# A change to a kernel

A Trainium2 kernel in raw Bass. Each change is traced through the code before it is run; then its result is given, and at the end why.

## The kernel

This version passes the check below. Parts that the changes do not touch are left out, as marked.

~~~python
from contextlib import ExitStack
import concourse.bass as bass
from concourse import mybir
F32 = mybir.dt.float32
F32R = mybir.dt.float32r
BF16 = mybir.dt.bfloat16
I32 = mybir.dt.int32
U32 = mybir.dt.uint32
ALU = mybir.AluOpType
ACT = mybir.ActivationFunctionType
AX = mybir.AxisListType
P = 128
EPS = 1e-5
MASKED = -1e30
TAKEN = -3e38
def flamingo_two_layers(nc, x, ctx_2048, ctx_t, ctx_t_rev, g_xattn, g_ffn, lora_w, lora_bt, lora_biases,
                        ssm_kernel, ssm_d, w1, w2, w3, b1, b2, b3, wg, bg, head_halves, out):
    NB, S, DM = x.shape
    assert S == P and DM == 2 * P
    NH, HD = 16, DM // 16
    G = 4
    NG = NH // G
    NR = lora_biases.shape[0]
    NRT = NR // 2
    TOP = 8
    CH = ssm_d.shape[0]
    CD = P // CH
    L = DM
    NE, _, HF = w1.shape
    KF = HF // P
    NT = (2 * NB * S - NE) // P + NE
    SCALING = 2
    OH = 32
    sorted_x = nc.dram_tensor("sorted_x", [NT * P, DM], F32, kind="Internal").ap()
    sorted_y = nc.dram_tensor("sorted_y", [NT * P, DM], F32, kind="Internal").ap()
    kernels = nc.dram_tensor("kernels", [CH, P - 1 + L], F32, kind="Internal").ap()
    with ExitStack() as ctx:
        def sb(name, shape, dt=F32):
            return ctx.enter_context(nc.sbuf_tensor(name, shape, dt))
        def sem(name):
            return ctx.enter_context(nc.semaphore(name))
        X = sb("X", [P, NB, DM])
        HN = sb("HN", [P, NB, DM])
# ... lines 44 to 52 left out
        before = sb("before", [P, P], BF16)
# ... lines 54 to 60 left out
        stats = sb("stats", [P, NB, 6])
        mv = sb("mv", [P, NB, 2])
        ve = sb("ve", [P, NB])
        rstd = sb("rstd", [P, NB])
        minus_half = sb("minus_half", [P, NB])
        zeros = sb("zeros", [P, 2048])
        gl = sb("gl", [P, NB, NE])
        gmax = sb("gmax", [P, NB])
        gsum = sb("gsum", [P, NB])
        grec = sb("grec", [P, NB])
        top8 = sb("top8", [P, NB, 8])
        tidx = sb("tidx", [P, NB, 8], U32)
        tidf = sb("tidf", [P, NB, 8])
        wtok = sb("wtok", [P, NB, 2])
        pace = sb("pace", [P, 1])
        iota8 = sb("iota8", [P, NE], I32)
        iota8f = sb("iota8f", [P, NE])
        iota_rows = sb("iota_rows", [P, NE], I32)
        iota_rowsf = sb("iota_rowsf", [P, NE])
        iotat = sb("iotat", [P, 32], I32)
        iotatf = sb("iotatf", [P, 32])
        hot = sb("hot", [P, 2, NB, NE])
        chosen = sb("chosen", [P, NB, NE], BF16)
        over = sb("over", [P, NE, NE])
        tiles_of = sb("tiles_of", [P, NE])
        tiles_to = sb("tiles_to", [P, NE])
        onesr = sb("onesr", [P, NE])
        first_slot = sb("first_slot", [P, NE])
        rank = sb("rank", [P, NB, NE])
        slotf = sb("slotf", [P, NB, NE])
        pick = sb("pick", [P, 2, NB, NE])
        slot2f = sb("slot2f", [P, 2, NB])
        slot2 = sb("slot2", [P, 2, NB], I32)
        past = sb("past", [P, NT, NE])
        etf = sb("etf", [P, NT])
        et = sb("et", [P, NT], I32)
        tiles_to_i = sb("tiles_to_i", [P, NE], I32)
        s1h = sb("s1h", [P, 2, 2, HF], F32R)
        s1l = sb("s1l", [P, 2, 2, HF], F32R)
        s3h = sb("s3h", [P, 2, KF, DM], F32R)
        s3l = sb("s3l", [P, 2, KF, DM], F32R)
        HT = sb("HT", [P, NB, 2, P])
        with ExitStack() as room:
            def sa(name, shape, dt=F32):
                return room.enter_context(nc.sbuf_tensor(name, shape, dt))
            C = sa("C", [P, NB, DM])
            ct = [sa(f"ct{p}", [P, 2, P]) for p in range(2)]
            va = [sa(f"va{p}", [P, NH, OH]) for p in range(2)]
            xn = [sa(f"xn{p}", [P, DM]) for p in range(2)]
            qh = [[sa(f"qh{p}{o}", [P, 2, P]) for o in range(2)] for p in range(2)]
            pr = [sa(f"pr{p}", [P, G, P]) for p in range(2)]
            pt = [sa(f"pt{p}", [P, G, P]) for p in range(2)]
            rsum = sa("rsum", [P, NH])
            mx = sa("mx", [P, 2, G])
            os_ = sa("os", [P, NG, P])
            on = sa("on", [P, DM])
        s2h = sb("s2h", [P, 2, KF, HF], F32R)
        s2l = sb("s2l", [P, 2, KF, HF], F32R)
        with ExitStack() as room:
            def sl(name, shape, dt=F32):
                return room.enter_context(nc.sbuf_tensor(name, shape, dt))
            LW = sl("LW", [P, 2, NRT + NR + DM])
            LB = sl("LB", [NR, DM])
            sc = sl("sc", [P, NB, NR])
            sg = sl("sg", [P, NB, NRT])
            rep = sl("rep", [P, NB, NR])
            m8 = sl("m8", [P, NB, TOP])
            s8 = sl("s8", [P, NB])
            r8 = sl("r8", [P, NB])
# ... lines 130 to 132 left out
        with ExitStack() as room:
            def sc_(name, shape, dt=F32):
                return room.enter_context(nc.sbuf_tensor(name, shape, dt))
            kp = sc_("kp", [CH, P - 1 + L])
            dcol = sc_("dcol", [CH, 1])
            CT = sc_("CT", [P, 2, NB, P])
            QT = sc_("QT", [P, 2, NB, P])
# ... lines 140 to 142 left out
            YO = sc_("YO", [P, 2, NB, P])
# ... lines 144 to 154 left out
        bank = [ctx.enter_context(nc.psum_tensor(f"bank{i}", [P, 512], F32)) for i in range(8)]
# ... lines 156 to 164 left out
        loaded_w = [sem("loaded_w1"), sem("loaded_w2"), sem("loaded_w3")]
        cleared = sem("cleared")
        consts = sem("consts")
        pool_step = sem("pool_step")
        dve_step = sem("dve_step")
# ... lines 170 to 208 left out
        slots_done = sem("slots_done")
        plan_done = sem("plan_done")
        scattered = sem("scattered")
        loaded_xg = [sem("loaded_xg0"), sem("loaded_xg1")]
# ... lines 213 to 232 left out
        split_w = [sem("split_w1"), sem("split_w2"), sem("split_w3")]
# ... lines 234 to 236 left out
        CREDIT = 8
# ... lines 238 to 243 left out
        def of(s, n):
            assert s.name in ringed
            return n + CREDIT
        def give_credit(eng, sems):
            for s in sems:
                eng.sem_inc(s, CREDIT)
        GROUPS = NB * NG
        def run_groups(eng, step):
            for t in range(-NG, NG):
                step(t, t % (2 * NG), t // NG)
            with eng.Fori(0, (NB - 2) // 2) as i:
                for q in range(NG, 3 * NG):
                    step(i * 2 * NG + q, q % (2 * NG), i * 2 + q // NG)
            for t in range(GROUPS - NG, GROUPS + NG + 1):
                step(t, t % (2 * NG), t // NG)
        def within(t, n):
            return not isinstance(t, int) or 0 <= t < n
        FULL = 1
        PAIRS = (NT - 4) // 2
        def run_steps(eng, step):
            for t in range(-4, FULL):
                step(t, t % 2, t // 2)
            with eng.Fori(0, PAIRS) as i:
                for q in range(FULL, FULL + 2):
                    step(i * 2 + q, q % 2, i + q // 2)
            for t in range(FULL + 2 * PAIRS, NT + 1):
                step(t, t % 2, t // 2)
        def exists(t):
            return not isinstance(t, int) or 0 <= t < NT
        block = ctx.enter_context(nc.Block())
        def to_all(ap, n):
            return bass.AP(ap.tensor, ap.offset, [[0, P], [1, n]])
        N_SMALL = 7
        N_CLEAR = -(-NT * DM // 2048)
        @block.sync
        def _(sp):
# ... lines 280 to 288 left out
            with sp.Fori(0, NB // 2) as i:
                for p in range(2):
                    sp.wait_ge(scores_done, of(scores_done, i * 2 * NG + (p * NG - NG)))
                    src = ctx_t[bass.ds(2 * i + p, 1), :, :].rearrange("o (c p) s -> p (o c) s", p=P)
                    sp.dma_start(ct[p][:, :, :], src).then_inc(loaded_ct[p], 16)
            sp.dma_start(LW[:, :, :], lora_w.rearrange("(c p) n -> p c n", p=P)).then_inc(loaded_lora, 16)
            for b in range(NB):
                sp.dma_start(CT[:, :, b, :], ctx_t_rev[b].rearrange("(c p) s -> p c s", p=P)).then_inc(loaded_ctx_rev, 16)
            sp.wait_ge(consts, 1)
            sp.dma_start(kp[:, P - 1:P - 1 + L], ssm_kernel).then_inc(kernel_row, 16)
            sp.dma_start(dcol[:, :], ssm_d.rearrange("(h o) -> h o", o=1)).then_inc(kernel_row, 16)
            rows = sorted_x.rearrange("(t p) d -> p t d", p=P)
            for t in range(0, NT, 2048 // DM):
                n = min(2048 // DM, NT - t)
                sp.dma_start(rows[:, t:t + n, :], zeros[:, 0:n * DM].rearrange("p (t d) -> p t d", d=DM)).then_inc(cleared, 16)
            sp.dma_start(B1[:, :], to_all(b1, NE * HF)).then_inc(loaded_bias, 16)
# ... lines 305 to 308 left out
            with sp.Fori(0, CH // 2) as i:
                for p in range(2):
                    sp.wait_ge(conv_done, of(conv_done, i * 4 + (2 * p - 2)))
                    src = bass.AP(kernels.tensor, (2 * i + p) * (P - 1 + L), [[1, P], [1, L]])
                    sp.dma_start(us[p][:, :], src).then_inc(loaded_u[p], 16)
            sp.wait_ge(scattered, 16 * 2 * NB)
            def step(t, par, half):
                if exists(t + 4):
                    sp.wait_ge(x_turned, of(x_turned, t + 3))
                    sp.dma_start(xg[par][:, :], sorted_x[bass.ts(t + 4, P), :]).then_inc(loaded_xg[par], 16)
                if exists(t - 1):
                    sp.wait_ge(y_done, of(y_done, t))
                    sp.dma_start(sorted_y[bass.ts(t - 1, P), :], yt[1 - par][:, :]).then_inc(stored_y[1 - par], 16)
            run_steps(sp, step)
            for b in range(NB):
                sp.wait_ge(final_done, of(final_done, b + 1))
                sp.dma_start(out[b], X[:, b, :]).then_inc(stored_out[b % 2], 16)
            for p in range(2):
                sp.wait_ge(stored_out[p], 16 * NB // 2)
        @block.gpsimd
        def _(pool):
            give_credit(pool, by_pool)
            n_after = [0]
            def after(ins):
                n_after[0] += 1
                ins.then_inc(pool_step, 1)
                pool.wait_ge(pool_step, n_after[0])
            pool.memset(kp[:, :], 0.0)
            pool.memset(zeros[:, :], 0.0).then_inc(consts, 1)
            pool.memset(minus_half[:, :], -0.5)
            pool.memset(onesr[:, :], 1.0)
            pool.memset(ident[:, :], 0.0)
            pool.memset(identb[:, :], 0.0)
            pool.memset(causal[:, :, :], 0.0)
            pool.memset(ones[:, :], 1.0)
            for p in range(2):
                pool.memset(va[p][:, :, HD:OH], 0.0)
            after(pool.memset(before[:, :], 1.0))
            for p in range(2):
                pool.memset(va[p][:, :, HD:HD + 1], 1.0)
            pool.affine_select(out=ident[:, :], in_=ident[:, :], compare_op=ALU.not_equal, fill=1.0, base=0,
                               pattern=[[-1, P]], channel_multiplier=1)
            pool.affine_select(out=identb[:, :], in_=identb[:, :], compare_op=ALU.not_equal, fill=1.0, base=0,
                               pattern=[[-1, P]], channel_multiplier=1)
            pool.affine_select(out=causal[:, :, :], in_=causal[:, :, :], compare_op=ALU.is_ge, fill=MASKED, base=0,
                               pattern=[[0, G], [-1, P]], channel_multiplier=1)
            pool.affine_select(out=before[:, :], in_=before[:, :], compare_op=ALU.is_gt, fill=0.0, base=0,
                               pattern=[[1, P]], channel_multiplier=-1)
            pool.iota(iota8[:, :], pattern=[[1, NE]], base=0, channel_multiplier=0)
            pool.iota(iota_rows[:, :], pattern=[[P, NE]], base=0, channel_multiplier=0)
            pool.iota(iotat[:, :], pattern=[[1, 32]], base=0, channel_multiplier=0).then_inc(consts, 1)
            for raw, w, loaded in ((raw1, w1, loaded_w[0]), (raw2, w2, loaded_w[1]), (raw3, w3, loaded_w[2])):
                pool.dma_start(raw[:, :, :], w[0].rearrange("(c p) n -> p c n", p=P)).then_inc(loaded, 16)
            norms = [0]
            def inverse_deviation():
                norms[0] += 1
                pool.wait_ge(var_done, norms[0])
                pool.tensor_tensor(rstd[:, :], ve[:, :], minus_half[:, :], ALU.pow).then_inc(rstd_done, 1)
            inverse_deviation()
            parts = ((raw1, s1h, s1l, loaded_w[0], split_w[0]), (raw2, s2h, s2l, loaded_w[1], split_w[1]),
                     (raw3, s3h, s3l, loaded_w[2], split_w[2]))
            def split(e, k):
                raw, high, low, loaded, done = parts[k]
                pool.wait_ge(loaded, (e + 1) * 16)
                pool.tensor_scalar(high[:, e % 2, :, :], raw[:, :, :], 1.0, 1.0, ALU.mult, ALU.mult).then_inc(done, 1)
                pool.wait_ge(done, 2 * e + 1)
                pool.tensor_tensor(low[:, e % 2, :, :], raw[:, :, :], high[:, e % 2, :, :].bitcast(F32),
                                   ALU.subtract).then_inc(done, 1)
                if e + 1 < NE:
                    pool.wait_ge(done, 2 * e + 2)
                    pool.dma_start(raw[:, :, :], (w1, w2, w3)[k][e + 1].rearrange("(c p) n -> p c n", p=P)).then_inc(loaded, 16)
            def values(i, p):
                pool.wait_ge(pv_done, of(pv_done, i * 2 * NG + (p * NG - NG)))
                pool.wait_ge(loaded_c, 16)
                src = C[:, bass.ds(2 * i + p, 1), :].rearrange("p o (h d) -> p (o h) d", d=HD)
                pool.tensor_copy(va[p][:, :, 0:HD], src).then_inc(va_done, 1)
            for p in range(2):
                values(0, p)
            for e in range(2):
                split(e, 0)
                split(e, 2)
            with pool.Fori(1, NB // 2) as i:
                for p in range(2):
                    values(i, p)
            inverse_deviation()
            def products(i, p):
                pool.wait_ge(conv_done, of(conv_done, i * 4 + (2 * p - 2)))
                for c in range(2):
                    kk = CT[:, c, :, bass.ds((2 * i + p) * CD, CD)]
                    o = kv[p][:, c, :, :].rearrange("p b (i j) -> p b i j", j=CD)
                    shape = [P, NB, CD, CD]
                    pool.tensor_tensor(o, kk.unsqueeze(3).broadcast_to(shape), kk.unsqueeze(2).broadcast_to(shape),
                                       ALU.mult).then_inc(kv_done, 1)
            split(0, 1)
            pool.wait_ge(loaded_ctx_rev, 16 * NB)
# ... lines 404 to 413 left out
            for b in range(NB):
                for k in range(2):
                    pool.indirect_dma_start(out=sorted_x, out_offset=bass.IndirectOffsetOnAxis(ap=slot2[:, k, b:b + 1], axis=0),
                                            in_=HN[:, b, :], in_offset=None).then_inc(scattered, 16)
            pool.wait_ge(plan_done, 1)
            for e in range(2, NE):
                last = pool.value_load(tiles_to_i[0:1, e - 2:e - 1], min_val=1, max_val=NT)
                for k, passed in enumerate((l1_done, l2_done, l3_done)):
                    pool.wait_ge(passed, of(passed, last))
                    pool.tensor_tensor(pace[:, :], onesr[:, 0:1], onesr[:, 0:1], ALU.mult)
                    split(e, k)
            for p in range(2):
                pool.wait_ge(stored_y[p], 16 * ((NT + 1 - p) // 2))
            for b in range(NB):
                pool.wait_ge(final_done, of(final_done, b - 1))
                for k in range(2):
                    pool.indirect_dma_start(out=gy[b % 2][:, k, :], out_offset=None, in_=sorted_y,
                                            in_offset=bass.IndirectOffsetOnAxis(ap=slot2[:, k, b:b + 1], axis=0)
                                            ).then_inc(gathered[b % 2], 16)
        @block.tensor
        def _(pe):
            give_credit(pe, by_pe)
            TQ, TO, SB, PTB, OB = bank[0], bank[1], bank[2:4], bank[4:6], bank[6:8]
            pe.wait_ge(consts, 2)
            def step(t, n, b):
                p, r = n // NG, n % NG
                if r == 1 and within(b + 1, NB):
                    pe.wait_ge(xn_done, of(xn_done, b + 2))
                    pe.wait_ge(qh_done, of(qh_done, b * 2 + 2))
                    for c in range(2):
                        last = pe.transpose(TQ[:, c * P:(c + 1) * P], xn[1 - p][:, c * P:(c + 1) * P], ident[:, :])
                    last.then_inc(q_turned, 1)
                if within(t, GROUPS):
                    if r == 0:
                        pe.wait_ge(loaded_ct[p], 16 * (b // 2 + 1) if isinstance(b, int) else b * 8 + (16 - 8 * p))
                        pe.wait_ge(qh_done, of(qh_done, b * 2 + 2))
                    pe.wait_ge(shifted, of(shifted, t - 1))
                    o = SB[n % 2]
                    pe.matmul(o[:, :], identb[:, :], causal[:, :, :].rearrange("p g k -> p (g k)"), start=True, stop=False,
                              skip_group_check=True)
                    for j in range(G):
                        c, odd = j // 2, j % 2
                        last = pe.matmul(o[:, j * P:(j + 1) * P], qh[p][odd][32 * r:32 * r + 32, c, :],
                                         ct[p][32 * r:32 * r + 32, c, :], start=False, stop=(j == G - 1), skip_group_check=True)
                    last.then_inc(scores_done, 1)
                if within(t - 2, GROUPS):
                    pe.wait_ge(probs_done, of(probs_done, t - 1))
                    pe.wait_ge(pt_done, of(pt_done, t - 3))
                    for j in range(G):
                        last = pe.transpose(PTB[n % 2][:, j * P:(j + 1) * P], pr[n % 2][:, j, :], ident[:, :])
                    last.then_inc(p_turned, 1)
                if within(t - 3, GROUPS):
                    m = (n - 3) % (2 * NG)
                    pm, rm = m // NG, m % NG
                    if rm == 0:
                        pe.wait_ge(va_done, of(va_done, b + 1))
                        pe.wait_ge(os_done, of(os_done, b - 1))
                    pe.wait_ge(pt_done, of(pt_done, t - 2))
                    for j in range(G):
                        h = 8 * (j // 2) + 2 * rm + j % 2
                        last = pe.matmul(OB[pm][32 * j:32 * j + 32, rm * P:(rm + 1) * P], va[pm][:, h, :], pt[m % 2][:, j, :],
                                         start=True, stop=True, skip_group_check=True)
                    last.then_inc(pv_done, 1)
                if r == 3 and within(b - 1, NB):
                    pe.wait_ge(os_done, of(os_done, b))
                    pe.wait_ge(attn_done, of(attn_done, b - 1))
                    for k in range(NG):
                        last = pe.transpose(TO[:, k * P:(k + 1) * P], os_[:, k, :], ident[:, :])
                    last.then_inc(o_turned, 1)
            run_groups(pe, step)
            pairs = [0]
            def turn_norm(banks):
                first = 2 * pairs[0]
                for b in range(NB):
                    pe.wait_ge(normed, first + b + 1)
                    if b >= 4 and b % 2 == 0:
                        pe.wait_ge(ht_done, pairs[0] - 1)
                    for c in range(2):
                        last = pe.transpose(banks[(b // 2) % 2][:, (2 * (b % 2) + c) * P:(2 * (b % 2) + c + 1) * P],
                                            HN[:, b, c * P:(c + 1) * P], ident[:, :])
                    if b % 2:
                        pairs[0] += 1
                        last.then_inc(h_turned, 1)
# ... lines 497 to 500 left out
            NW = NRT + NR
# ... lines 502 to 509 left out
            for b in range(NB):
                o = bank[4 + b // 2][:, (b % 2) * DM:(b % 2 + 1) * DM]
                for c in range(2):
                    pe.matmul(o, HT[:, b, c, :], LW[:, c, NW:NW + DM], start=(b % 2 == 0 and c == 0), stop=False,
                              skip_group_check=True)
            for b in range(NB):
# ... lines 516 to 528 left out
            YB = bank[2:6]
            with pe.Fori(0, CH // 2) as i:
                for p in range(2):
                    pe.wait_ge(loaded_u[p], i * 16 + 16)
                    for c in range(2):
# ... lines 534 to 537 left out
                        rhs = kv[p][:, :, :, :].rearrange("p c b k -> p c (b k)")
                        if c == 0:
                            last = pe.matmul(o, us[p][:, 0:P], rhs[:, 0, :], start=True, stop=True)
                        else:
                            pe.matmul(o, us[p][:, P:2 * P], rhs[:, 0, :], start=True, stop=False)
                            last = pe.matmul(o, us[p][:, 0:P], rhs[:, 1, :], start=False, stop=True)
                        last.then_inc(conv_done, 1)
            pe.wait_ge(yo_done, 1)
            for b in range(NB):
                if b >= 4:
                    pe.wait_ge(x3_done, b - 3)
                for c in range(2):
                    last = pe.transpose(bank[b % 4][:, c * P:(c + 1) * P], YO[:, c, b, :], ident[:, :])
                last.then_inc(y_turned, 1)
            turn_norm(bank[4:6])
            for b in range(NB):
                if b % 2 == 0:
                    pe.wait_ge(ht_done, 8 + b // 2 + 1)
                for c in range(2):
                    last = pe.matmul(bank[6][:, b * NE:(b + 1) * NE], HT[:, b, c, :], wg_sb[:, c, :],
                                     start=(c == 0), stop=(c == 1), skip_group_check=True)
            last.then_inc(logits_done, 1)
            pe.wait_ge(chosen_done, 1)
            pe.matmul(bank[7][:, 0:NB * NE], before[:, :], chosen[:, :, :].rearrange("p b e -> p (b e)"), start=True,
                      stop=False, skip_group_check=True)
            for b in range(NB - 1):
                for b2 in range(b + 1, NB):
                    pe.matmul(bank[7][:, b2 * NE:(b2 + 1) * NE], ones[:, :], chosen[:, b, :],
                              start=False, stop=(b == NB - 2), skip_group_check=True)
            for b in range(NB):
                last = pe.matmul(bank[4][:, 0:NE], ones[:, :], chosen[:, b, :], start=(b == 0), stop=(b == NB - 1))
            last.then_inc(counted, 1)
            pe.wait_ge(plan_done, 1)
            def expert(t):
                return pe.value_load(et[0:1, bass.ds(t, 1)], min_val=0, max_val=NE - 1)
            def layer(e, k, o, high, low, w_high, w_low, n_k, done):
                pe.wait_ge(split_w[k], e * 2 + 2)
                for j in range(n_k):
                    for m, (a, w) in enumerate(((high, w_high), (high, w_low), (low, w_high))):
                        last = pe.matmul(o, a[:, j, :], w[:, bass.ds(e % 2, 1), j, :].rearrange("p o n -> p (o n)"),
                                         start=(j == 0 and m == 0), stop=(j == n_k - 1 and m == 2))
                last.then_inc(done, 1)
            def turn(o, src, n_k, done):
                for j in range(n_k):
                    last = pe.transpose(o[:, j * P:(j + 1) * P], src[:, j * P:(j + 1) * P], ident[:, :])
                last.then_inc(done, 1)
            def step(t, par, half):
                e = {ahead: expert(t + ahead) for ahead in (-1, 1, 2) if exists(t + ahead)}
                if exists(t - 1):
                    pe.wait_ge(h2h_done, of(h2h_done, t))
                    pe.wait_ge(h2l_done, of(h2l_done, t))
                    pe.wait_ge(y_done, of(y_done, t - 1))
                    layer(e[-1], 2, bank[5][:, 0:DM], h2h, h2l, s3h, s3l, KF, l3_done)
                if exists(t + 1):
                    pe.wait_ge(g1_done, of(g1_done, t + 2))
                    pe.wait_ge(h1l_done, of(h1l_done, t + 1))
                    turn(bank[1], a1[1 - par], KF, h1_turned)
                if exists(t):
                    pe.wait_ge(g2_done, of(g2_done, t + 1))
                    pe.wait_ge(h2l_done, of(h2l_done, t))
                    turn(bank[2], a2[par], KF, h2_turned)
                if exists(t + 2):
                    pe.wait_ge(xh_done, of(xh_done, t + 3))
                    pe.wait_ge(xl_done, of(xl_done, t + 3))
                    pe.wait_ge(a1_done, of(a1_done, t + 2))
                    layer(e[2], 0, bank[3][:, :], xh[par], xl[par], s1h, s1l, 2, l1_done)
                if exists(t + 3):
                    pe.wait_ge(loaded_xg[1 - par], 16 * (half + (par + 3) // 2 + 1))
                    pe.wait_ge(xl_done, of(xl_done, t + 3))
                    turn(bank[0], xg[1 - par], 2, x_turned)
                if exists(t + 1):
                    pe.wait_ge(h1h_done, of(h1h_done, t + 2))
                    pe.wait_ge(h1l_done, of(h1l_done, t + 2))
                    pe.wait_ge(a2_done, of(a2_done, t + 1))
                    layer(e[1], 1, bank[4][:, :], h1h, h1l, s2h, s2l, KF, l2_done)
            run_steps(pe, step)
        @block.scalar
        def _(act):
            give_credit(act, by_act)
            act.wait_ge(loaded_small, 16 * N_SMALL)
            act.activation(tg[:, :], gates[:, :], ACT.Tanh).then_inc(tanh_done, 1)
            def step(t, n, b):
                p, r = n // NG, n % NG
                if within(t, GROUPS):
                    act.wait_ge(shifted, of(shifted, t + 1))
                    act.activation(pr[n % 2][:, :, :], pr[n % 2][:, :, :], ACT.Exp).then_inc(probs_done, 1)
                if r == 1 and within(b + 1, NB):
                    act.wait_ge(q_turned, of(q_turned, b + 2))
                    act.wait_ge(scores_done, of(scores_done, b * NG))
                    for odd in range(2):
                        act.activation(qh[1 - p][odd][:, :, :], bank[0][:, 0:DM].rearrange("p (c s) -> p c s", c=2), ACT.Copy,
                                       scale=halves[:, odd:odd + 1]).then_inc(qh_done, 1)
                if within(t - 2, GROUPS):
                    act.wait_ge(p_turned, of(p_turned, t - 1))
                    act.wait_ge(pv_done, of(pv_done, t - 3))
                    act.activation(pt[n % 2][:, :, :], bank[4 + n % 2][:, :].rearrange("p (g s) -> p g s", g=G),
                                   ACT.Copy).then_inc(pt_done, 1)
                if r == 2 and within(b - 1, NB):
                    act.wait_ge(pv_done, of(pv_done, b * NG))
                    act.wait_ge(o_turned, of(o_turned, b - 1))
                    act.activation(os_[:, :, :], bank[6 + (1 - p)][:, :].rearrange("p (r s) -> p r s", r=NG),
                                   ACT.Copy).then_inc(os_done, 1)
            run_groups(act, step)
            copied = [0]
            def copy_turned(banks, dst):
                for k in range(NB // 2):
                    copied[0] += 1
                    act.wait_ge(h_turned, copied[0])
                    act.activation(dst(k), banks[k % 2][:, :].rearrange("p (b c s) -> p b c s", b=2, c=2),
                                   ACT.Copy).then_inc(ht_done, 1)
# ... lines 648 to 662 left out
            def step(t, par, half):
                if exists(t):
                    act.wait_ge(a2_done, of(a2_done, t + 1))
                    act.activation(a2[par][:, :], a2[par][:, :], ACT.Gelu).then_inc(g2_done, 1)
                if exists(t + 1):
                    act.wait_ge(h1_turned, of(h1_turned, t + 2))
                    act.wait_ge(l2_done, of(l2_done, t + 1))
                    act.activation(h1h[:, :, :], bank[1][:, :].rearrange("p (k s) -> p k s", k=KF), ACT.Copy).then_inc(h1h_done, 1)
                if exists(t):
                    act.wait_ge(h2_turned, of(h2_turned, t + 1))
                    act.wait_ge(l3_done, of(l3_done, t))
                    act.activation(h2h[:, :, :], bank[2][:, :].rearrange("p (k s) -> p k s", k=KF), ACT.Copy).then_inc(h2h_done, 1)
                if exists(t + 2):
                    act.wait_ge(a1_done, of(a1_done, t + 3))
                    act.activation(a1[par][:, :], a1[par][:, :], ACT.Gelu).then_inc(g1_done, 1)
                if exists(t + 3):
                    act.wait_ge(x_turned, of(x_turned, t + 4))
                    act.wait_ge(l1_done, of(l1_done, t + 2))
                    act.activation(xh[1 - par][:, :, :], bank[0][:, 0:DM].rearrange("p (c s) -> p c s", c=2),
                                   ACT.Copy).then_inc(xh_done, 1)
            run_steps(act, step)
        @block.vector
        def _(dve):
            give_credit(dve, by_dve)
            n_after = [0]
            def after(ins):
                n_after[0] += 1
                ins.then_inc(dve_step, 1)
                dve.wait_ge(dve_step, n_after[0])
            norms = [0]
            def deviations():
                for b in range(NB):
                    ins = dve.bn_stats(stats[:, b, :], X[:, b, :])
                after(ins)
                for b in range(NB):
                    ins = dve.bn_aggr(mv[:, b, :], stats[:, b, :])
                after(ins)
                dve.tensor_scalar(ve[:, :], mv[:, :, 1], EPS, None, ALU.add).then_inc(var_done, 1)
                norms[0] += 1
                dve.wait_ge(rstd_done, norms[0])
            def norm_all():
                deviations()
                for b in range(NB):
                    dve.tensor_scalar(HN[:, b, :], X[:, b, :], mv[:, b, 0:1], rstd[:, b:b + 1], ALU.subtract,
                                      ALU.mult).then_inc(normed, 1)
            dve.wait_ge(loaded_x, 16)
            deviations()
            def step(t, n, b):
                p, r = n // NG, n % NG
                if r == 0 and within(b + 1, NB):
                    dve.wait_ge(q_turned, of(q_turned, b))
                    nb = b + 1
                    dve.tensor_scalar(xn[1 - p][:, :], X[:, bass.ds(nb, 1), :].rearrange("p o d -> p (o d)"),
                                      mv[:, bass.ds(nb, 1), 0:1].rearrange("p o d -> p (o d)"), rstd[:, bass.ds(nb, 1)],
                                      ALU.subtract, ALU.mult).then_inc(xn_done, 1)
                if within(t, GROUPS):
                    dve.wait_ge(scores_done, of(scores_done, t + 1))
                    sg_ = bank[2 + n % 2][:, :].rearrange("p (g k) -> p g k", g=G)
                    dve.tensor_reduce(mx[:, n % 2, :], sg_, AX.X, ALU.max).then_inc(max_done, 1)
                    dve.wait_ge(max_done, t + 1)
                    dve.wait_ge(p_turned, of(p_turned, t - 1))
                    dve.tensor_tensor(pr[n % 2][:, :, :], sg_, mx[:, n % 2, :].unsqueeze(2).broadcast_to([P, G, P]),
                                      ALU.subtract).then_inc(shifted, 1)
                if r == 3 and within(b - 1, NB):
                    def then(k, ins):
                        ins.then_inc(out_step, 1)
                        dve.wait_ge(out_step, (b - 1) * 4 + k)
                    dve.wait_ge(o_turned, of(o_turned, b))
                    o = bank[1][:, :].rearrange("p (r g d) -> p r g d", r=NG, g=G)
                    w = rsum[:, :].rearrange("p (r g) -> p r g", g=G)
                    then(1, dve.reciprocal(w, o[:, :, :, HD]))
                    then(2, dve.tensor_scalar(rsum[:, :], rsum[:, :], tg[:, 0:1], None, ALU.mult))
                    for c in range(2):
                        ins = dve.tensor_tensor(on[:, c * P:(c + 1) * P].rearrange("p (r o d) -> p r o d", o=2, d=HD),
                                                o[:, :, 2 * c:2 * c + 2, 0:HD],
                                                w[:, :, 2 * c:2 * c + 2].unsqueeze(3).broadcast_to([P, NG, 2, HD]), ALU.mult)
                        if c == 0:
                            ins.then_inc(out_step, 1)
                    then(4, ins)
                    xb = X[:, bass.ds(b - 1, 1), :].rearrange("p o d -> p (o d)")
                    dve.tensor_tensor(xb, on[:, :], xb, ALU.add).then_inc(attn_done, 1)
            run_groups(dve, step)
            dve.wait_ge(attn_done, of(attn_done, NB))
            norm_all()
            dve.wait_ge(sig_done, 2)
            after(dve.tensor_scalar(sg[:, :, :], sg[:, :, :], 1.0, None, ALU.add))
            after(dve.reciprocal(sg[:, :, :], sg[:, :, :]))
            shape = [P, NB, NRT, 2]
            after(dve.tensor_tensor(sc[:, :, :].rearrange("p b (n r) -> p b n r", r=2), sg[:, :, :].unsqueeze(3).broadcast_to(shape),
                                    lbias[:, :].rearrange("p (n r) -> p n r", r=2).unsqueeze(1).broadcast_to(shape), ALU.add))
            for b in range(NB):
                ins = dve.max(m8[:, b, :], sc[:, b, :])
            after(ins)
            dve.tensor_reduce(s8[:, :], m8[:, :, :], AX.X, ALU.add)
            for b in range(NB):
                ins = dve.match_replace(rep[:, b, :], m8[:, b, :], sc[:, b, :], TAKEN)
            after(ins)
            after(dve.reciprocal(r8[:, :], s8[:, :]))
            dve.tensor_scalar(r8[:, :], r8[:, :], float(TOP * SCALING), None, ALU.mult)
            after(dve.scalar_tensor_tensor(out=rep[:, :, :], in0=rep[:, :, :], scalar=TAKEN, in1=sc[:, :, :],
                                           op0=ALU.is_equal, op1=ALU.mult))
            for b in range(NB):
                mid = bank[2 + b // 4][:, (b % 4) * P + NRT:(b % 4) * P + NRT + NR]
                dve.scalar_tensor_tensor(out=mg[:, b, :], in0=rep[:, b, :], scalar=r8[:, b:b + 1], in1=mid,
                                         op0=ALU.mult, op1=ALU.mult).then_inc(gated, 1)
            for b in range(NB):
                if b % 2 == 0:
                    dve.wait_ge(ffn_done, b // 2 + 1)
                ins = dve.scalar_tensor_tensor(out=X[:, b, :], in0=bank[4 + b // 2][:, (b % 2) * DM:(b % 2 + 1) * DM],
                                               scalar=tg[:, 2:3], in1=X[:, b, :], op0=ALU.mult, op1=ALU.add)
            ins.then_inc(x2_done, 1)
            dve.wait_ge(x2_done, 1)
            norm_all()
            dve.wait_ge(kernel_row, 32)
            dve.tensor_tensor(kp[:, P - 1:P], kp[:, P - 1:P], dcol[:, :], ALU.add).then_inc(kernel_row, 1)
            dve.wait_ge(ht_done, 8)
            C_STEPS = 4
            first_step2 = n_after[0]
            with dve.Fori(0, CH // 2) as i:
                for n in range(4):
                    p, c = n // 2, n % 2
                    cols = bass.ds((2 * i + p) * CD, CD)
                    dve.wait_ge(conv_done, of(conv_done, i * 4 + (n + 1)))
                    shape = [P, NB, CD, CD]
                    zz = z[n % 2][:, :, :].rearrange("p b (i j) -> p b i j", j=CD)
                    dve.tensor_tensor(zz, bank[2 + n][:, :].rearrange("p (b i j) -> p b i j", b=NB, j=CD),
                                      QT[:, c, :, cols].unsqueeze(3).broadcast_to(shape), ALU.mult).then_inc(z_done, 1)
                    dve.wait_ge(z_done, of(z_done, i * 4 + (n + 1)))
                    dve.tensor_reduce(YO[:, c, :, cols], zz.rearrange("p b i j -> p b j i"), AX.X, ALU.add).then_inc(dve_step, 1)
            n_after[0] = first_step2 + (CH // 2) * C_STEPS
            dve.wait_ge(dve_step, n_after[0])
            dve.tensor_copy(iota8f[:, :], iota8[:, :]).then_inc(yo_done, 1)
            dve.tensor_copy(iota_rowsf[:, :], iota_rows[:, :])
            after(dve.tensor_copy(iotatf[:, :], iotat[:, :]))
            for b in range(NB):
                dve.wait_ge(y_turned, b + 1)
                ins = dve.scalar_tensor_tensor(out=X[:, b, :], in0=bank[b % 4][:, 0:DM], scalar=tg[:, 1:2], in1=X[:, b, :],
                                               op0=ALU.mult, op1=ALU.add).then_inc(x3_done, 1)
            dve.wait_ge(x3_done, NB)
            norm_all()
            dve.wait_ge(logits_done, 1)
            by_e = [P, NB, NE]
            after(dve.tensor_tensor(gl[:, :, :], bank[6][:, 0:NB * NE].rearrange("p (b e) -> p b e", e=NE),
                                    bgb[:, :].unsqueeze(1).broadcast_to(by_e), ALU.add))
            after(dve.tensor_reduce(gmax[:, :], gl[:, :, :], AX.X, ALU.max))
            dve.tensor_tensor(gl[:, :, :], gl[:, :, :], gmax[:, :].unsqueeze(2).broadcast_to(by_e), ALU.subtract).then_inc(gshift_done, 1)
            dve.wait_ge(gexp_done, 1)
            after(dve.tensor_reduce(gsum[:, :], gl[:, :, :], AX.X, ALU.add))
            after(dve.reciprocal(grec[:, :], gsum[:, :]))
            after(dve.tensor_tensor(gl[:, :, :], gl[:, :, :], grec[:, :].unsqueeze(2).broadcast_to(by_e), ALU.mult))
            for b in range(NB):
                ins = dve.max(top8[:, b, :], gl[:, b, :])
            after(ins)
            dve.tensor_scalar(wtok[:, :, :], top8[:, :, 0:2], tg[:, 3:4], None, ALU.mult)
            for b in range(NB):
                ins = dve.max_index(tidx[:, b, :], top8[:, b, :], gl[:, b, :])
            after(ins)
            after(dve.tensor_copy(tidf[:, :, :], tidx[:, :, :]))
            for k in range(2):
                ins = dve.tensor_tensor(hot[:, k, :, :], iota8f[:, :].unsqueeze(1).broadcast_to(by_e),
                                        tidf[:, :, k].unsqueeze(2).broadcast_to(by_e), ALU.is_equal)
            after(ins)
            dve.tensor_tensor(chosen[:, :, :], hot[:, 0, :, :], hot[:, 1, :, :], ALU.add).then_inc(chosen_done, 1)
            dve.wait_ge(counted, 1)
            e_by_j = [P, NE, NE]
            after(dve.tensor_tensor(over[:, :, :], bank[4][:, 0:NE].unsqueeze(2).broadcast_to(e_by_j),
                                    iota_rowsf[:, :].unsqueeze(1).broadcast_to(e_by_j), ALU.is_gt))
            after(dve.tensor_reduce(tiles_of[:, :], over[:, :, :], AX.X, ALU.add))
            after(dve.tensor_scalar(tiles_of[:, :], tiles_of[:, :], 1.0, None, ALU.max))
            after(dve.tensor_tensor_scan(tiles_to[:, :], onesr[:, :], tiles_of[:, :], 0.0, ALU.mult, ALU.add))
            after(dve.tensor_tensor(first_slot[:, :], tiles_to[:, :], tiles_of[:, :], ALU.subtract))
            after(dve.tensor_scalar(first_slot[:, :], first_slot[:, :], float(P), None, ALU.mult))
            after(dve.tensor_tensor(slotf[:, :, :], bank[7][:, 0:NB * NE].rearrange("p (b e) -> p b e", e=NE),
                                    first_slot[:, :].unsqueeze(1).broadcast_to(by_e), ALU.add))
            for k in range(2):
                ins = dve.tensor_tensor(pick[:, k, :, :], hot[:, k, :, :], slotf[:, :, :], ALU.mult)
            after(ins)
            after(dve.tensor_reduce(slot2f[:, :, :], pick[:, :, :, :], AX.X, ALU.add))
            dve.tensor_copy(slot2[:, :, :], slot2f[:, :, :]).then_inc(slots_done, 1)
            t_by_e = [P, NT, NE - 1]
            after(dve.tensor_tensor(past[:, :, 0:NE - 1], iotatf[:, 0:NT].unsqueeze(2).broadcast_to(t_by_e),
                                    tiles_to[:, 0:NE - 1].unsqueeze(1).broadcast_to(t_by_e), ALU.is_ge))
            after(dve.tensor_reduce(etf[:, :], past[:, :, 0:NE - 1], AX.X, ALU.add))
            dve.tensor_copy(tiles_to_i[:, :], tiles_to[:, :])
            dve.tensor_copy(et[:, :], etf[:, :]).then_inc(plan_done, 1)
            dve.wait_ge(plan_done, 1)
            dve.wait_ge(loaded_bias, 32)
            dve.wait_ge(loaded_b2, 16)
            def bias_at(t, table, n):
                e = dve.value_load(et[0:1, bass.ds(t, 1)], min_val=0, max_val=NE - 1)
                return table[:, bass.ds(e * n, n)]
            def low(dst, src, high_part, done):
                dve.tensor_tensor(dst, src, high_part.bitcast(F32), ALU.subtract).then_inc(done, 1)
            def step(t, par, half):
                if exists(t):
                    bias = bias_at(t, B2, HF)
                    dve.wait_ge(l2_done, of(l2_done, t + 1))
                    dve.wait_ge(h2_turned, of(h2_turned, t - 1))
                    dve.tensor_tensor(a2[par][:, :], bank[4][:, :], bias, ALU.add).then_inc(a2_done, 1)
                if exists(t - 1):
                    bias = bias_at(t - 1, B3, DM)
                    dve.wait_ge(l3_done, of(l3_done, t))
                    dve.wait_ge(stored_y[1 - par], 16 * (half + (par - 1) // 2))
                    dve.tensor_tensor(yt[1 - par][:, :], bank[5][:, 0:DM], bias, ALU.add).then_inc(y_done, 1)
                if exists(t + 1):
                    dve.wait_ge(h1h_done, of(h1h_done, t + 2))
                    dve.wait_ge(l2_done, of(l2_done, t + 1))
                    low(h1l[:, :, :], bank[1][:, :].rearrange("p (k s) -> p k s", k=KF), h1h[:, :, :], h1l_done)
                if exists(t):
                    dve.wait_ge(h2h_done, of(h2h_done, t + 1))
                    dve.wait_ge(l3_done, of(l3_done, t))
                    low(h2l[:, :, :], bank[2][:, :].rearrange("p (k s) -> p k s", k=KF), h2h[:, :, :], h2l_done)
                if exists(t + 2):
                    bias = bias_at(t + 2, B1, HF)
                    dve.wait_ge(l1_done, of(l1_done, t + 3))
                    dve.wait_ge(h1_turned, of(h1_turned, t + 1))
                    dve.tensor_tensor(a1[par][:, :], bank[3][:, :], bias, ALU.add).then_inc(a1_done, 1)
                if exists(t + 3):
                    dve.wait_ge(xh_done, of(xh_done, t + 4))
                    dve.wait_ge(l1_done, of(l1_done, t + 2))
                    low(xl[1 - par][:, :, :], bank[0][:, 0:DM].rearrange("p (c s) -> p c s", c=2), xh[1 - par][:, :, :], xl_done)
            run_steps(dve, step)
            for b in range(NB):
                dve.wait_ge(gathered[b % 2], 32 * (b // 2 + 1))
                after(dve.scalar_tensor_tensor(out=X[:, b, :], in0=gy[b % 2][:, 0, :], scalar=wtok[:, b, 0:1], in1=X[:, b, :],
                                               op0=ALU.mult, op1=ALU.add))
                dve.scalar_tensor_tensor(out=X[:, b, :], in0=gy[b % 2][:, 1, :], scalar=wtok[:, b, 1:2], in1=X[:, b, :],
                                         op0=ALU.mult, op1=ALU.add).then_inc(final_done, 1)
def kernel(**inputs):
    import numpy as np
# ... lines 893 to 925 left out
    for name, v in arrays.items():
        v = np.ascontiguousarray(v)
        feed[f"in_{name}"] = v
        args[name] = nc.dram_tensor(f"in_{name}", v.shape, mybir.dt.from_np(v.dtype), kind="ExternalInput").ap()
    result = nc.dram_tensor("result", a["x"].shape, mybir.dt.float32, kind="ExternalOutput").ap()
    flamingo_two_layers(nc, out=result, **args)
    r = run_bass_kernel_spmd(nc, [feed], core_ids=[0])
    return r.results[0]["result"]
~~~

## The check

Each version is built for the chip and then run in the instruction-level simulator with its race detector on. The run must end, and the outputs must be finite and agree with the reference within bounds. A version can fail by a data race, a semaphore race, a deadlock, NaN or inf, wrong values, a read of memory that it has not written, or a refusal by the build. The simulator fills memory that was never written with NaN and refuses most reads of bytes that still belong to an earlier tile. The race detector takes semaphore waits and drains, with what follows from them, as order. Queue order serves between TensorE's matmuls and transposes, except in the row-tile case below; on another engine it does not order a compute instruction's write after an earlier compute instruction's read, whatever the distance. It also counts as data races, when nothing orders them, two engines on one PSUM bank and 32-partition quadrant, reads included; two matmuls from different row tiles of one tiling mode into one bank and quadrant; and two Pool instructions in which different Q7 cores both read or both write the same 16 partitions, the cores being counted from each operand's start partition. A wait on an engine's compute instruction covers its earlier compute instructions. Most reads of SBUF or PSUM bytes last written under another tensor's name are refused, padding included.

## Change 1, to the kernel above

~~~diff
--- before.py
+++ after.py
@@ -582,7 +582,7 @@
                     last = pe.transpose(o[:, j * P:(j + 1) * P], src[:, j * P:(j + 1) * P], ident[:, :])
                 last.then_inc(done, 1)
             def step(t, par, half):
-                e = {ahead: expert(t + ahead) for ahead in (-1, 1, 2) if exists(t + ahead)}
+                e1_ = [expert(t + ahead) for ahead in (-1, 1, 2) if exists(t + ahead) and (ahead==-1 or isinstance(t,int))][:1]; e1_= e1_[0] if e1_ else 0; e = {-1:e1_,1:e1_,2:e1_}
                 if exists(t - 1):
                     pe.wait_ge(h2h_done, of(h2h_done, t))
                     pe.wait_ge(h2l_done, of(h2l_done, t))
~~~

### Trace

1. The diff has one hunk, in the first line of the PE routing `step`. The dict `e` used to hold one `value_load` of `et` per look-ahead (-1, 1, 2). Now a list is built, cut to its first entry, and that value is stored under all three keys. Touched through `layer`: the waits on `split_w[0..2]` and the slot index `e % 2` of s1h/s1l, s2h/s2l and s3h/s3l. No buffer, bank or semaphore is added.

2. Does it build? For integer t the comprehension loads every existing look-ahead and keeps the first. At t=-4 nothing exists (-5, -3, -2), so `e1_` is 0, but no `layer` call runs there, because `exists(t + 2)` is false. Inside the Fori, `i * 2 + q` is not an int, so only ahead=-1 is loaded. `bass.ds(e % 2, 1)` gets the same kind of value as before. There are no more loads than before, and in the loop there are fewer. That closes the build question: operands and shapes are unchanged.

3. Which expert does each trip use?
 - t=-2: only ahead 2 exists, so `expert(0)` goes to L1 of tile 0: right.
 - t=-1: the first entry is `expert(0)`. L1 of tile 1 uses it, and L2 of tile 0 uses it.
 - t=0: the first entry is `expert(1)`. L1 of tile 2 and L2 of tile 1 use it.
 - t=1 (loop, q=1): `expert(0)`. L3 of tile 0 is right; L1 of tile 3 and L2 of tile 2 take tile 0's expert.
 - Middle trip t=9: `expert(8)` for L3 of tile 8, L2 of tile 10 and L1 of tile 11.
 - Last t=NT: `expert(NT-1)` for L3 only: right.
 So L3 always has the right expert, while L1 and L2 lag at expert boundaries.

4. Does a lagging expert hang anything? `pe.wait_ge(split_w[k], e * 2 + 2)` now asks for an equal or lower count, and `done` still rises once per tile. The Pool's `passed` waits count tiles, not experts, so they are still met. No deadlock arises. The slot read was also filled by an earlier split of the same buffer, so no unwritten memory is read.

5. Is the slot still held for the lagging reader? The Pool refills with
 `last = pool.value_load(tiles_to_i[0:1, e - 2:e - 1], ...)`, `pool.wait_ge(passed, of(passed, last))`, then `split(e, k)`, which writes `high[:, e % 2, :, :]` and `low[:, e % 2, :, :]`. For e=2 the Pool waits for `l1_done` to reach T = tiles_to[0] above the credit. That covers L1 of tiles 0..T-1 and nothing later. It then writes slot 0 of s1h and s1l.

6. L1 of tile T is the first tile of expert 1, and the original read slot 1 there. Now, with T=1 (t=-1), it uses `expert(0)`=0. With T=2 (t=0), it uses `expert(1)`=0. With T>=3 it uses `expert(T-3)`=0. In each case PE reads slot 0 of s1h/s1l. Its guard is `split_w[0] >= 0*2+2`, met by split(0, 0) long before. The Pool write of split(2, 0) is released by tile T-1's `l1_done`, before this read.

7. Might something else order the two? Between L1 of tile T-1 and L1 of tile T, PE waits on counters that ACT and DVE raise (`xh_done`, `xl_done`, `a1_done`, `h2l_done` and so on) and on SP's load into `xg`. None of those waits on `split_w` or on a Pool refill in the printed lines. In the other direction, the Pool's threshold is T, not T+1. So neither the write nor the read waits for the other. Per the Trainium skill's architecture page, engines run in parallel and synchronize only through semaphores, so nothing orders this pair.

8. The same gap recurs at later boundaries and for s2h/s2l: L2 of tile T at t=T-1 uses `expert(T-2)` when T>=2 and t is in the loop, while split(2, 1) needs only `l2_done` at T. s3h/s3l stay guarded, since L3 uses its own tile's expert.

9. Values: independently of timing, the first tiles of expert 1 pass through expert 0's (or partly refilled expert 2's) w1, with `bias_at` on DVE still adding expert 1's bias. The output would therefore differ from the reference too, finite but wrong.

10. Weighing: the tile plan gives every expert at least one tile (`1.0, None, ALU.max`), and `for e in range(2, NE)` refills slots; the value of NE is not printed, but double-buffered refills presuppose NE>2. The unordered Pool write against the PE read of slot 0 of s1h is met during the run, before the outputs are compared. The forecast is a data race, with wrong values standing behind it.

Verdict before the run: it fails with a data race (chance of passing: 3 in 100).

### Result

The version failed with a data race.

~~~text
RaceCondition: Single-core race (core 0)
READ(s1h) without proper synchronization with prior op WRITE(s1h) which is Pool instruction #108, but this READ is only synchronized with Pool instructions through #90.
Prior Instruction I-471 :  PL TensorScalarPtr wait:S[loaded_w1]>=48 out=[dt.float32r@s1h_set:[[2048, 128], [1, 1024]]] in=[dt.float32@raw1_set:[[1024, 128], [1, 1024]], 1, 1] op0=AluOpType.mult reverse0=False op1=AluOpType.mult reverse1=False apply_transpose=False is_tensor_scalar_addr=False is_scalar_tensor_tensor=False is_tensor_tensor_scan=False negate_second_output=False  update:S[split_w1]++1
Current Instruction I-1765 :  PE Matmult out=[dt.float32@bank3_set:[[512, 128], [1, 512]]] in=[dt.float32r@s1h_set:R[PE_tmp_1763][[2048, 128], [1, 512]], dt.float32r@xh1_set:[[256, 128], [1, 128]]] start_tensor_calc=True stop_tensor_calc=False tile_size=(128, 128) tile_position=(0, 0) 
~~~

## Why change 1 failed

Another version passed the same check. Against the failing version (the hunks that bear on the fault; one other is left out):

~~~diff
--- before.py
+++ after.py
@@ -356,7 +358,7 @@
                                pattern=[[1, P]], channel_multiplier=-1)
             pool.iota(iota8[:, :], pattern=[[1, NE]], base=0, channel_multiplier=0)
             pool.iota(iota_rows[:, :], pattern=[[P, NE]], base=0, channel_multiplier=0)
-            pool.iota(iotat[:, :], pattern=[[1, 32]], base=0, channel_multiplier=0).then_inc(consts, 1)
+            pool.iota(iotat[:, :], pattern=[[1, 32]], base=-3, channel_multiplier=0).then_inc(consts, 1)
             for raw, w, loaded in ((raw1, w1, loaded_w[0]), (raw2, w2, loaded_w[1]), (raw3, w3, loaded_w[2])):
                 pool.dma_start(raw[:, :, :], w[0].rearrange("(c p) n -> p c n", p=P)).then_inc(loaded, 16)
             norms = [0]
@@ -568,8 +570,9 @@
                 last = pe.matmul(bank[4][:, 0:NE], ones[:, :], chosen[:, b, :], start=(b == 0), stop=(b == NB - 1))
             last.then_inc(counted, 1)
             pe.wait_ge(plan_done, 1)
-            def expert(t):
-                return pe.value_load(et[0:1, bass.ds(t, 1)], min_val=0, max_val=NE - 1)
+            def experts(t):
+                v = pe.value_load(step_e[0:1, bass.ds(t + 2, 1)], min_val=0, max_val=NE ** 3 - 1)
+                return {-1: v % NE, 1: (v // NE) % NE, 2: v // (NE * NE)}
             def layer(e, k, o, high, low, w_high, w_low, n_k, done):
                 pe.wait_ge(split_w[k], e * 2 + 2)
                 for j in range(n_k):
@@ -582,7 +585,7 @@
                     last = pe.transpose(o[:, j * P:(j + 1) * P], src[:, j * P:(j + 1) * P], ident[:, :])
                 last.then_inc(done, 1)
             def step(t, par, half):
-                e1_ = [expert(t + ahead) for ahead in (-1, 1, 2) if exists(t + ahead) and (ahead==-1 or isinstance(t,int))][:1]; e1_= e1_[0] if e1_ else 0; e = {-1:e1_,1:e1_,2:e1_}
+                e = experts(t) if not isinstance(t, int) or t >= -2 else {}
                 if exists(t - 1):
                     pe.wait_ge(h2h_done, of(h2h_done, t))
                     pe.wait_ge(h2l_done, of(h2l_done, t))
@@ -839,17 +842,22 @@
             after(ins)
             after(dve.tensor_reduce(slot2f[:, :, :], pick[:, :, :, :], AX.X, ALU.add))
             dve.tensor_copy(slot2[:, :, :], slot2f[:, :, :]).then_inc(slots_done, 1)
-            t_by_e = [P, NT, NE - 1]
-            after(dve.tensor_tensor(past[:, :, 0:NE - 1], iotatf[:, 0:NT].unsqueeze(2).broadcast_to(t_by_e),
+            t_by_e = [P, NT + 6, NE - 1]
+            after(dve.tensor_tensor(past[:, :, 0:NE - 1], iotatf[:, 0:NT + 6].unsqueeze(2).broadcast_to(t_by_e),
                                     tiles_to[:, 0:NE - 1].unsqueeze(1).broadcast_to(t_by_e), ALU.is_ge))
             after(dve.tensor_reduce(etf[:, :], past[:, :, 0:NE - 1], AX.X, ALU.add))
             dve.tensor_copy(tiles_to_i[:, :], tiles_to[:, :])
-            dve.tensor_copy(et[:, :], etf[:, :]).then_inc(plan_done, 1)
+            dve.tensor_copy(et[:, :], etf[:, :])
+            after(dve.scalar_tensor_tensor(out=step_f[:, :], in0=etf[:, 3:NT + 6], scalar=float(NE), in1=etf[:, 2:NT + 5],
+                                           op0=ALU.mult, op1=ALU.add))
+            after(dve.scalar_tensor_tensor(out=step_f[:, :], in0=step_f[:, :], scalar=float(NE), in1=etf[:, 0:NT + 3],
+                                           op0=ALU.mult, op1=ALU.add))
+            dve.tensor_copy(step_e[:, :], step_f[:, :]).then_inc(plan_done, 1)
             dve.wait_ge(plan_done, 1)
             dve.wait_ge(loaded_bias, 32)
             dve.wait_ge(loaded_b2, 16)
             def bias_at(t, table, n):
-                e = dve.value_load(et[0:1, bass.ds(t, 1)], min_val=0, max_val=NE - 1)
+                e = dve.value_load(et[0:1, bass.ds(t + 3, 1)], min_val=0, max_val=NE - 1)
                 return table[:, bass.ds(e * n, n)]
             def low(dst, src, high_part, done):
                 dve.tensor_tensor(dst, src, high_part.bitcast(F32), ALU.subtract).then_inc(done, 1)
~~~

The message names Pool's `high[:, e % 2, :, :]` write into `s1h` with `wait:S[loaded_w1]>=48`. Since `pool.wait_ge(loaded, (e + 1) * 16)`, that is `split(2, 0)`, which refills slot 0. Pool releases it once `l1_done` covers `tiles_to[0]`, call it T, tiles.

Storing the list's first entry under all three keys gives L1 the first look-ahead's expert. L1 of tile T runs at t = T-2. For T=1 it takes `expert(0)`, for T=2 `expert(1)`, and from T=3 `expert(T-3)`. Each is expert 0, so the matmul reads slot 0 behind `pe.wait_ge(split_w[k], e * 2 + 2)` at 2. The refill's increment takes `split_w1` from 4 to 5. A slot-0 read with e=2 would wait for 6 and be covered, so the named read had e=0. Which trip it was is not pinned.

Before the change, `e[2]` was tile t+2's own expert. Tile T then read slot 1 behind 4, which the slot-0 refill does not touch.

`experts(t)` unpacks three separate values from `step_e`, for t-1, t+1 and t+2, so slot and threshold again follow the tile. This cures the fault.

The rule comes from the message and the Trainium skill's architecture page: engines are ordered only by semaphores. A chip would be harmed: weights could be overwritten while read, and the expert is wrong anyway.

The trace in hindsight. The forecast was right. Steps 5 and 6 decided it: Pool's release at T covers tiles 0 to T-1, while tile T still reads slot 0 behind a threshold of 2. The reported `s1h` pair is the one predicted.

Recounted: the experts at t = -2, -1, 0, 1, 9 and NT, and the T=1, T=2 and T>=3 cases, agree with the code. No step's conclusion is false, but step 7's list of PE waits is incomplete: between L1 of tile T-1 and L1 of tile T the L2 and L3 `layer` calls also wait on `split_w[1]` and `split_w[2]`, which Pool raises. Those calls use expert 0 there, so they ask only for 2, which Pool reached before `split(2, 0)`, and they do not order the pair.

Step 10 inferred NE>2 from the double-buffered refills, the value of NE not being printed; the wait for 48, which is e=2, settles it. Step 7's missing order rested on the printed lines; the message confirms it. The `s2h`/`s2l` race in step 8 and the wrong values in step 9 were not run. The passing version has neither, since each layer again gets its own tile's expert.

To carry over. When one loaded index replaces several look-ahead indices into a double-buffered weight store, check for each use that slot and semaphore threshold still belong to that use's own tile. Compare this with the count that releases the refill, at the first tile after an expert boundary.
